# A change to a kernel

A Trainium2 kernel in raw Bass. Each change is traced through the code before it is run; then its result is given, and at the end why.

## The inputs

From the reference program:

~~~python
kernel_name = 'mk_cond_resid_d2_seqx_r4_496147'
_drawn_inputs = setup_inputs
def setup_inputs(seed: int=0):
    np.random.seed(seed)
    _w = jnp.asarray
    def _rec_inputs():
        import jax
        import jax.numpy as jnp
        _rk = jax.random.key(seed)
        x = 7.22e-05 + 1 * jax.random.normal(jax.random.fold_in(_rk, 1), (16, 256, 512), jnp.float32)
        _lenS = 256 - jax.random.randint(jax.random.fold_in(_rk, 7), (16,), 0, max(1, 256 // 4) + 1, jnp.int32)
        _lenS2 = 256 - jax.random.randint(jax.random.fold_in(_rk, 8), (16,), 0, max(1, 256 // 4) + 1, jnp.int32)
        cond_2048 = jax.random.bernoulli(jax.random.fold_in(_rk, 11), 0.5063, (16, 512)).astype(jnp.float32)
        return (x, cond_2048)
    x, cond_2048 = _rec_inputs()
    def _L0_cond_setup():
        import jax, jax.numpy as jnp
        import numpy as np
        NH = 8
        NEG = -1e+30
        key = jax.random.key(seed)
        k1, k2, k3, k4 = jax.random.split(key, 4)
        B, D, T = (4, 256, 512)
        x = jax.random.normal(k1, (B, D, T), dtype=jnp.float32)
        mask = jax.random.randint(k2, (B, T), 0, 2).astype(jnp.float32)
        lim = float(np.sqrt(6.0 / (D + D)))
        Wq = jax.random.uniform(k3, (D, D), dtype=jnp.float32, minval=-lim, maxval=lim)
        Wo = jax.random.uniform(k4, (D, D), dtype=jnp.float32, minval=-lim, maxval=lim)
        return {'x': x, 'mask': mask, 'Wq': Wq, 'Wo': Wo}
    _L0_cond_all = _L0_cond_setup()
    _L0_cond_in = {k: v for k, v in _L0_cond_all.items() if k in ('Wq', 'Wo')}
    del _L0_cond_all
    def _L1_cond_setup():
        import jax, jax.numpy as jnp
        import numpy as np
        import math
        D_MODEL = 256
        NUM_HEAD = 16
        NEG_INF = -1e+30
        key = jax.random.key(seed)
        k_x, k_m, k_q, k_k, k_v = jax.random.split(key, 5)
        B, C, T = (4, D_MODEL, 512)
        x = jax.random.normal(k_x, (B, C, T), dtype=jnp.float32)
        mask = (jax.random.uniform(k_m, (B, T)) < 0.9).astype(jnp.float32)
        limit = math.sqrt(6.0 / (C + C))
        Wq = jax.random.uniform(k_q, (C, C), minval=-limit, maxval=limit, dtype=jnp.float32)
        Wk = jax.random.uniform(k_k, (C, C), minval=-limit, maxval=limit, dtype=jnp.float32)
        Wv = jax.random.uniform(k_v, (C, C), minval=-limit, maxval=limit, dtype=jnp.float32)
        b = jnp.zeros((1,), dtype=jnp.float32)
        return {'x': x, 'mask': mask, 'Wq': Wq, 'Wk': Wk, 'Wv': Wv, 'b': b}
    _L1_cond_all = _L1_cond_setup()
    _L1_cond_in = {k: v for k, v in _L1_cond_all.items() if k in ('Wq', 'Wk', 'Wv', 'b')}
    del _L1_cond_all
    return {'x': x, 'cond_2048': cond_2048, 'L0_cond_Wq': _L0_cond_in['Wq'], 'L0_cond_Wo': _L0_cond_in['Wo'], 'L1_cond_Wq': _L1_cond_in['Wq'], 'L1_cond_Wk': _L1_cond_in['Wk'], 'L1_cond_Wv': _L1_cond_in['Wv'], 'L1_cond_b': _L1_cond_in['b']}
def setup_inputs(seed=0):
    import zlib
    import numpy as np
    out = dict(_drawn_inputs(seed))
    spreads = {}
    factors = {}
    for name, (base, spread) in spreads.items():
        noise = np.random.default_rng([zlib.crc32(name.encode()), seed]).standard_normal(out[name].shape)
        drawn = base * np.exp(spread * noise) if base else spread * noise
        out[name] = jnp.asarray(drawn.astype(out[name].dtype))
    for name, factor in factors.items():
        out[name] = (out[name] * factor).astype(out[name].dtype)
    return out
~~~

## The kernel

This version passes the check below. Parts that the changes do not touch are left out, as marked.

~~~python
from contextlib import ExitStack
import concourse.bass as bass
from concourse import mybir
F32 = mybir.dt.float32
F32R = mybir.dt.float32r
ALU = mybir.AluOpType
ACT = mybir.ActivationFunctionType
AX = mybir.AxisListType
P = 128
GROUP = 4
NEG = -1e30
PART = 32
MASK_ROW = 3 * PART
MAX_ROW = MASK_ROW + 2
def due(count):
    return not (isinstance(count, int) and count <= 0)
def build_layer(nc, layer, x_in, mask, bias, w_in, w_out, unit_rows, ident_in, x_out):
    B, D, T = x_in.shape
    C = D // P
    first = layer == 0
    H = 8 if first else 16
    DK = D // H
    G = H // GROUP
    KC = T // P
    QC = T // P
    RSCALE = float(DK) ** 0.5
    SCALE = 1.0 / RSCALE
    KINDS = ["Q"] if first else ["Q", "K"]
    MASKED = "Q" if first else "K"
    SOURCE = {"Q": "Q", "K": "K", "V": "Q" if first else "V"}
# ... lines 31 to 42 stand in the diff
        def sb(n, shape, dt=F32):
            return ctx.enter_context(nc.sbuf_tensor(name(n), shape, dt))
        def ps(n):
            return ctx.enter_context(nc.psum_tensor(name(n), [P, 512], F32))
        def sem(n):
            return ctx.enter_context(nc.semaphore(name(n)))
        def dram(n, shape):
            return nc.dram_tensor(name(n), shape, F32, kind="Internal").ap()
        parts_dram = {(k, p): dram(f"{k}{p}_parts", (B, D, T)) for k in KINDS for p in ("hi", "lo")}
        mask_rows = dram("mask_rows", (2, B, T))
        keep_rows = dram("keep_rows", (B, T))
        max_rows = dram("max_rows", (B * G, 32, P))
        sum_rows = dram("sum_rows", (B * G, GROUP, T))
        inv_rows = dram("inv_rows", (B * G, GROUP, T))
        q_tile = sb("q_tile", [P, 2, QSLOTS, T], F32R)
        k_tile = sb("k_tile", [P, 2, H, T], F32R)
        probs = sb("probs", [P, 2, GROUP, T])
        v_tile = sb("v_tile", [P, 2, KC, H, 32])
        x_tile = sb("x_tile", [P, C, T])
        x_hi = sb("x_hi", [P, 2, C, T], F32R)
        x_lo = sb("x_lo", [P, 2, C, T], F32R)
        mask_b = sb("mask_b", [P, T])
# ... lines 65 to 71 stand in the diff
        sums_flat = sb("sums_flat", [P, T // 32])
        inv_flat = sb("inv_flat", [P, T // 32])
        inv_sum = sb("inv_sum", [P, T])
        ident = sb("ident", [P, P])
        row_max = sb("row_max", [P, 2, GROUP * QC])
        max_split = sb("max_split", [P, 2 * GROUP * QC])
        max_t = sb("max_t", [2 * GROUP * QC, P])
        keep, mrow, mrow_hi, mrow_lo = (probs[0:B, 0, j] for j in range(4))
        bias_col = sb("bias_col", [B, 2])
        if first:
            w_o = sb("w_o", [P, C, D])
            ones = sb("ones", [P, 32])
            sums_sb = sb("sums_sb", [P, T])
            context = sb("context", [P, 2, C, T])
            resid = sb("resid", [P, C, T])
            x1 = sb("x1", [P, C, T])
        else:
            unit = sb("unit", [P, 2])
            y_tile = sb("y_tile", [P, G, T])
        s_bank = [ps("s0"), ps("s1")]
        st_bank = [ps("st0"), ps("st1")]
# ... lines 93 to 100 stand in the diff
        tiles_set = sem("tiles_set")
# ... lines 102 to 107 stand in the diff
        x_loaded = sem("x_loaded")
        mask_loaded = sem("mask_loaded")
        x_hi_done = sem("x_hi_done")
        x_split = sem("x_split")
        proj_full = {k: sem(f"proj_full_{k}") for k in ("V", "Q", "K", "O")}
        proj_read = {k: sem(f"proj_read_{k}") for k in ("V", "Q", "K", "O")}
        masked = sem("masked")
# ... lines 115 to 121 stand in the diff
        max_split_done = sem("max_split_done")
        maxt_full = sem("maxt_full")
        maxt_read = sem("maxt_read")
        maxt_stored = sem("maxt_stored")
        maxt_loaded = sem("maxt_loaded")
        st_full = sem("st_full")
        exp_done = sem("exp_done")
        pv_done = sem("pv_done")
# ... lines 130 to 140 left out
        RESID_LOADS = 1 if first else GROUP
        OUT_STORES = 1 if first else GROUP
# ... lines 143 to 150 left out
        def exists(n, ahead):
            return not isinstance(n, int) or n + ahead < B
        def max_units(n, par, g):
            for ahead, chunks in ((1, range(AHEAD, QC)), (2, range(AHEAD))):
                m, mp, mg = (n, par, g + ahead) if g + ahead < G else (n + 1, 1 - par, g + ahead - G)
                if g + ahead >= G and not exists(n, 1):
                    continue
                for qc in chunks:
                    for j in range(GROUP):
                        yield m, mp, mg, qc, j
        def first_units():
            for g, chunks in ((0, range(QC)), (1, range(AHEAD))):
                for qc in chunks:
                    for j in range(GROUP):
                        yield 0, 0, g, qc, j
        def units_of_step(n, par, g, c):
            per = GROUP * QC
            return list(max_units(n, par, g))[per * c // KC:per * (c + 1) // KC]
        def completes(u):
            return u[3] == QC - 1 and u[4] == GROUP - 1
        def unit_ahead(kind):
            return {"V": 1, "Q": 2, "K": 2, "O": -1}[kind]
        def unit_of_step(n, s):
            if s not in UNITS:
                return None
            kind, half = UNITS[s]
            m = n + unit_ahead(kind)
# ... lines 178 to 184 stand in the diff
        @block.sync
# ... lines 186 to 214 stand in the diff
                sp.wait_ge(hi_done[k], 2 * (n + 1))
                sp.dma_start(parts_dram[k, "hi"][n].rearrange("(c p) t -> p c t", p=P), hi[k][:].bitcast(F32)).then_inc(parts_stored[k], 16)
                sp.wait_ge(lo_done[k], 2 * (n + 1))
                sp.dma_start(parts_dram[k, "lo"][n].rearrange("(c p) t -> p c t", p=P), lo[k][:].bitcast(F32)).then_inc(parts_stored[k], 16)
            def store_max(m, mp, g):
                gg = m * G + g
                sp.wait_ge(maxt_read, gg + 1)
                sp.dma_start(max_rows[gg], max_t[:, :]).then_inc(maxt_stored, 16)
            def load_max(m, mp, g):
                gg = m * G + g
                sp.wait_ge(maxt_stored, 16 * (gg + 1))
                if first:
                    dst = q_tile[MAX_ROW:ROWS, mp, g * GROUP:(g + 1) * GROUP]
                    src = max_rows[gg].rearrange("(hl j c) p -> hl j (c p)", hl=2, j=GROUP)
                else:
                    dst = q_tile[MAX_ROW:ROWS, mp, g * 2:(g + 1) * 2]
                    src = max_rows[gg].rearrange("(hl j c) p -> hl j (c p)", hl=4, j=2)
                sp.dma_start(dst.bitcast(F32), src).then_inc(maxt_loaded, 16)
            def spread_sums(gg, gpar):
                if first:
                    sp.wait_ge(sums_read, gg + 1)
                    src = sums_sb[0:P:32]
                else:
                    sp.wait_ge(ctx_read, gg + 1)
                    src = ctx_sb[DK:P:32, gpar]
                sp.dma_start(sum_rows[gg], src).then_inc(sums_stored, 16)
# ... lines 241 to 245 left out
            def load_inv(gg):
                sp.wait_ge(inv_stored, 16 * (gg + 1))
                if due(gg):
                    sp.wait_ge(scaled, gg)
                sp.dma_start(inv_sum[:, :], inv_rows[gg].unsqueeze(1).broadcast_to([GROUP, 32, T])).then_inc(inv_loaded, 16)
            def load_resid(n):
                if first:
                    if due(n):
                        sp.wait_ge(proj_read["O"], 2 * n)
                    sp.dma_start(resid[:, :], x_in[n].rearrange("(c p) t -> p c t", p=P)).then_inc(resid_loaded, 16)
                else:
                    if due(n):
                        sp.wait_ge(out_stored, 16 * OUT_STORES * n)
                    else:
                        sp.wait_ge(y_set, 1)
                    src = x_in[n].rearrange("(g j r) t -> j r g t", j=GROUP, r=DK)
                    for j in range(GROUP):
                        sp.dma_start(y_tile[32 * j:32 * j + DK], src[j]).then_inc(resid_loaded, 16)
            def store_out(n):
                if first:
                    sp.wait_ge(proj_read["O"], 2 * (n + 1))
                    sp.dma_start(x_out[n].rearrange("(c p) t -> p c t", p=P), x1[:, :]).then_inc(out_stored, 16)
                else:
                    sp.wait_ge(added, G * (n + 1))
                    dst = x_out[n].rearrange("(g j r) t -> j r g t", j=GROUP, r=DK)
                    for j in range(GROUP):
                        sp.dma_start(dst[j], y_tile[32 * j:32 * j + DK]).then_inc(out_stored, 16)
            sp.dma_start(keep[:, :], mask).then_inc(consts_loaded, 16)
            sp.dma_start(bias_col[:, 0:1], bias.unsqueeze(0).broadcast_to([B, 1])).then_inc(consts_loaded, 16)
            sp.dma_start(ident[:, :], ident_in).then_inc(consts_loaded, 16)
            if first:
                sp.dma_start(w_o[:, :], w_out.rearrange("(c p) o -> p c o", p=P)).then_inc(consts_loaded, 16)
            else:
                sp.dma_start(unit[96:128, :], unit_rows).then_inc(consts_loaded, 16)
# ... lines 280 to 289 stand in the diff
            sp.dma_start(mask_rows[0], mrow_hi[:, :]).then_inc(mrow_stored, 16)
# ... lines 291 to 325 stand in the diff
                    if due(before + 1):
                        store_inv(before)
                    for u in ready:
# ... lines 329 to 342 stand in the diff
            load_inv(B * G - 1)
            if first:
                store_out(B - 2)
                load_resid(B - 1)
            store_out(B - 1)
            sp.wait_ge(out_stored, 16 * OUT_STORES * B)
        @block.gpsimd
        def _(pool):
            if first:
                pool.memset(ones[:, :], 1.0).then_inc(one_set, 1)
                pool.wait_ge(one_set, 1)
                pool.memset(q_tile[96:128].bitcast(F32), 1.0).then_inc(tiles_set, 1)
                pool.memset(k_tile[96:128].bitcast(F32), 1.0).then_inc(tiles_set, 1)
                pool.wait_ge(tiles_set, 2)
            else:
                pool.memset(v_tile[:, :], 1.0).then_inc(v_set, 1)
                pool.memset(y_tile[:, :], 0.0).then_inc(y_set, 1)
                pool.wait_ge(v_set, 1)
# ... lines 361 to 366 stand in the diff
                    pool.wait_ge(proj_read[k], 2 * n + half + 1)
                    pool.tensor_tensor(raw[k][:, half], raw[k][:, half], mask_b[:, :], ALU.mult).then_inc(masked, 1)
                    pool.wait_ge(masked, 2 * n + half + 1)
                pool.wait_ge(hi_done[k], 2 * n + half + 1)
                if due(n):
                    pool.wait_ge(parts_stored[k], 32 * n)
                pool.tensor_tensor(lo[k][:, half], raw[k][:, half], hi[k][:, half].bitcast(F32), ALU.subtract).then_inc(lo_done[k], 1)
            def scale_context(n, par, g):
                gg = n * G + g
                pool.wait_ge(ctx_read, gg + 1)
                if first:
                    if due(n - 1):
                        pool.wait_ge(proj_full["O"], 2 * (n - 1))
                    pool.wait_ge(inv_loaded, 16 * (gg + 1))
                    pool.tensor_tensor(context[:, par, g], ctx_sb[:, g % 2], inv_sum[:, :], ALU.mult).then_inc(scaled, 1)
                else:
                    pool.wait_ge(inv_loaded, 16 * (gg + 1))
                    pool.tensor_tensor(ctx_sb[:, g % 2], ctx_sb[:, g % 2], inv_sum[:, :], ALU.mult).then_inc(scaled, 1)
# ... lines 385 to 390 stand in the diff
            for k in KINDS:
                for half in range(2):
                    split_unit(k, half, 1)
# ... lines 394 to 399 stand in the diff
                    if g > 0:
                        scale_context(n, par, g - 1)
                    elif due(n):
                        scale_context(n - 1, 1 - par, G - 1)
            batches(pool, batch)
# ... lines 405 to 421 stand in the diff
                else:
                    act.wait_ge(proj_read[kind], 2 * n + half + 1)
                if due(n):
                    act.wait_ge(parts_stored[kind], 32 * n)
                act.activation(hi[kind][:, half], raw[kind][:, half], ACT.Copy).then_inc(hi_done[kind], 1)
            def read_max(m, g):
                gg = m * G + g
                act.wait_ge(maxt_full, gg + 1)
                if due(gg):
                    act.wait_ge(maxt_stored, 16 * gg)
                act.activation(max_t[:, :], maxt_bank[0:2 * GROUP * QC, 0:P], ACT.Copy).then_inc(maxt_read, 1)
            def read_context(gg, gpar):
                act.wait_ge(pv_done, KC * (gg + 1))
                if first:
                    if due(gg):
                        act.wait_ge(sums_stored, 16 * gg)
                    act.activation(sums_sb[:, :], ctx_bank[1][:, :], ACT.Copy).then_inc(sums_read, 1)
                if due(gg - 1):
                    act.wait_ge(scaled if first else added, gg - 1)
# ... lines 441 to 451 stand in the diff
                late = None
                for g in range(G):
                    done = [u for u in max_units(n, par, g) if completes(u)]
                    for c in range(KC):
                        step = n * STEPS + g * KC + c
                        for j in range(GROUP):
                            act.wait_ge(st_full, GROUP * step + j + 1)
                            if j == 0 and due(step - 1):
                                act.wait_ge(pv_done, step - 1)
                            act.activation(probs[:, (g * KC + c) % 2, j], st_bank[j % 2][:, :], ACT.Exp, scale=SCALE).then_inc(exp_done, 1)
# ... lines 462 to 464 left out
                        if c == 0 and due(n * G + g):
                            read_context(n * G + g - 1, (g - 1) % 2)
                        unit_here = unit_of_step(n, g * KC + c)
                        if unit_here and unit_here[0] == "V":
                            read_v(unit_here[1], unit_here[2], 1 - par)
                        elif unit_here and unit_here[0] in KINDS:
                            read_unit(*unit_here)
                            late = unit_here
                        if c == QC - AHEAD and done:
                            read_max(done[0][0], done[0][2])
                if late:
                    take_hi(*late)
            batches(act, batch)
            read_context(B * G - 1, (G - 1) % 2)
# ... lines 479 to 512 stand in the diff
                    dve.wait_ge(max_split_done, m * G + g - 1)
                dve.wait_ge(s_full, n + 1)
                col = j * QC + qc if first else (j % 2) * 2 * QC + (j // 2) * QC + qc
                dve.tensor_reduce(row_max[:, g % 2, col:col + 1], s_bank[j % 2][:, :], AX.X, ALU.max).then_inc(max_done, 1)
            def split_max(m, g):
                gg = m * G + g
                dve.wait_ge(max_done, GROUP * QC * (gg + 1))
                if due(gg):
                    dve.wait_ge(maxt_full, gg)
                outer = 1 if first else 2
                view = max_split[:, :].rearrange("p (o hl r) -> p hl o r", o=outer, hl=2)
                src = row_max[:, g % 2].rearrange("p (o r) -> p o r", o=outer)
                dve.tensor_scalar(view[:, 0].bitcast(F32R), src, -1.0, None, ALU.mult).then_inc(max_neg, 1)
                dve.wait_ge(max_neg, gg + 1)
                dve.scalar_tensor_tensor(out=view[:, 1].bitcast(F32R), in0=src, scalar=-1.0, in1=view[:, 0],
                                         op0=ALU.mult, op1=ALU.subtract).then_inc(max_split_done, 1)
            def invert_sums(gg):
                dve.wait_ge(sums_loaded, 16 * (gg + 1))
                if due(gg):
                    dve.wait_ge(inv_stored, 16 * gg)
                dve.reciprocal(inv_flat[:, :], sums_flat[:, :]).then_inc(inv_done, 1)
            def add_resid(half, n):
                dve.wait_ge(resid_loaded, 16 * (n + 1))
                dve.wait_ge(proj_full["O"], 2 * n + half + 1)
# ... lines 537 to 544 stand in the diff
                    split_max(m, g)
            def batch(n, par):
                for g in range(G):
                    for c in range(KC):
                        for u in units_of_step(n, par, g, c):
# ... lines 550 to 557 stand in the diff
                        if unit_here and unit_here[0] == "O":
                            add_resid(*unit_here[1:])
            batches(dve, batch)
            invert_sums(B * G - 1)
            if first:
                for half in range(2):
# ... lines 564 to 586 stand in the diff
                    if i == len(jobs) - 1:
                        done.then_inc(proj_full[kind], 1)
                    if (i + 1) * GROUP // len(jobs) > i * GROUP // len(jobs):
                        yield
# ... lines 591 to 598 stand in the diff
                          k_tile[0:MAX_ROW, mp, h], start=True, stop=True).then_inc(s_full, 1)
            def transpose_max(m, g):
                gg = m * G + g
                pe.wait_ge(max_split_done, gg + 1)
                if due(gg):
                    pe.wait_ge(maxt_read, gg)
                pe.matmul(maxt_bank[0:2 * GROUP * QC, 0:P], max_split[:, :], ident[:, :], start=True, stop=True).then_inc(maxt_full, 1)
            def scores_t(n, par, g, c, j):
                unit_no = GROUP * (n * STEPS + g * KC + c) + j
                h = g * GROUP + j
                if c == 0 and j == 0:
                    pe.wait_ge(maxt_loaded, 16 * (n * G + g + 1))
                if due(unit_no - 1):
                    pe.wait_ge(exp_done, unit_no - 1)
                pe.matmul(st_bank[j % 2][:, :], k_tile[0:ROWS, par, h, c * P:(c + 1) * P],
                          q_tile[0:ROWS, par, q_slot(h)], start=True, stop=True).then_inc(st_full, 1)
            def attend(n, par, g, c):
                step = n * STEPS + g * KC + c
                gg = n * G + g
                pe.wait_ge(exp_done, GROUP * (step + 1))
                if c == 0:
                    pe.wait_ge(proj_read["V"], 2 * (n + 1))
                    if due(gg if first else gg - 1):
                        pe.wait_ge(ctx_read, gg if first else gg - 1)
                    if first and due(gg):
                        pe.wait_ge(sums_read, gg)
                bank = ctx_bank[0 if first else g % 2]
                for j in range(GROUP):
                    last = pe.matmul(bank[32 * j:32 * j + 32, :], v_tile[:, par, c, g * GROUP + j],
                                     probs[:, (g * KC + c) % 2, j], start=c == 0, stop=c == KC - 1)
                if first:
                    for j in range(GROUP):
                        last = pe.matmul(ctx_bank[1][32 * j:32 * j + 32, :], ones[:, :],
# ... lines 632 to 649 stand in the diff
                        tenant[0] = (proj_read["O"], 2 * n - 2) if first else (proj_read["K"], 2 * (n + 1) + 2)
                for g in range(G):
                    pending = None
                    for c in range(KC):
                        units = units_of_step(n, par, g, c)
                        unit_here = unit_of_step(n, g * KC + c)
                        pieces = iter(())
                        if unit_here:
                            kind, half, m = unit_here
                            pieces = project(kind, half, m, 1 - par if kind in "VO" else par)
                        for j in range(GROUP):
                            for u in units[len(units) * j // GROUP:len(units) * (j + 1) // GROUP]:
                                scores(*u)
                                if completes(u):
                                    pending = (u[0], u[2])
                            scores_t(n, par, g, c, j)
                            if j == 1:
                                if c > 0:
                                    attend(n, par, g, c - 1)
                                elif g > 0:
                                    attend(n, par, g - 1, KC - 1)
                                elif due(n):
                                    attend(n - 1, 1 - par, G - 1, KC - 1)
                            if j > 0:
                                next(pieces, None)
                        for _ in pieces:
                            pass
# ... lines 677 to 680 left out
            attend(B - 1, 1, G - 1, KC - 1)
            if first:
                for half in range(2):
                    for _ in project("O", half, B - 1, 1):
                        pass
def build(nc, x, mask, wq0_t, wo0_t, wq1_t, wk1_t, wv1_t, bias, unit_rows, ident, out):
    x1 = nc.dram_tensor("x1_scratch", x.shape, F32, kind="Internal").ap()
    build_layer(nc, 0, x, mask, bias, {"Q": wq0_t}, wo0_t, None, ident, x1)
    build_layer(nc, 1, x1, mask, bias, {"Q": wq1_t, "K": wk1_t, "V": wv1_t}, None, unit_rows, ident, out)
def kernel(x, cond_2048, L0_cond_Wq, L0_cond_Wo, L1_cond_Wq, L1_cond_Wk, L1_cond_Wv, L1_cond_b):
# ... lines 691 to 709 left out
    args = [nc.dram_tensor(f"in_{k}", a.shape, F32, kind="ExternalInput").ap() for k, a in arrays.items()]
    args.append(nc.dram_tensor("out", arrays["x"].shape, F32, kind="ExternalOutput").ap())
# ... lines 712 to 714 left out
~~~

## The check

Each version is built for the chip and then run in the instruction-level simulator with its race detector on. The run must end, and the outputs must be finite and agree with the reference within bounds. A version can fail by a data race, a semaphore race, a deadlock, NaN or inf, wrong values, a read of memory that it has not written, or a refusal by the build. The simulator fills memory that was never written with NaN and refuses most reads of bytes that still belong to an earlier tile. The race detector takes semaphore waits and drains, with what follows from them, as order. Queue order serves between TensorE's matmuls and transposes, except in the row-tile case below; on another engine it does not order a compute instruction's write after an earlier compute instruction's read, whatever the distance. It also counts as data races, when nothing orders them, two engines on one PSUM bank and 32-partition quadrant, reads included; two matmuls from different row tiles of one tiling mode into one bank and quadrant; and two Pool instructions in which different Q7 cores both read or both write the same 16 partitions, the cores being counted from each operand's start partition. A wait on an engine's compute instruction covers its earlier compute instructions. Most reads of SBUF or PSUM bytes last written under another tensor's name are refused, padding included.

## Change 1, to the kernel above

~~~diff
--- before.py
+++ after.py
@@ -31,12 +31,14 @@
     QSLOTS = D // PART
     ROWS = MAX_ROW + (2 if first else 4)
     STEPS = G * KC
+    STACKS = 2
     AHEAD = 2 if first else 3
+    SPLIT_STEP = 0 if first else 3
     INV_STEP = KC - 2
     if first:
-        UNITS = {0: ("V", 0), 1: ("V", 1), 2: ("Q", 0), 3: ("Q", 1), STEPS - 2: ("O", 0), STEPS - 1: ("O", 1)}
+        UNITS = {4: ("V", 0), 5: ("V", 1), 2: ("Q", 0), 3: ("Q", 1), STEPS - 2: ("O", 0), STEPS - 1: ("O", 1)}
     else:
-        UNITS = {2 * i: (kind, i % 2) for i, kind in enumerate("VVQQKK")}
+        UNITS = {0: ("V", 0), 3: ("V", 1), 6: ("Q", 0), 8: ("Q", 1), 10: ("K", 0), 11: ("K", 1)}
     RAW_LOADS = 3 + (3 if first else 6) + 1 + (1 if first else 0)
     name = lambda s: f"l{layer}_{s}"
     with ExitStack() as ctx:
@@ -65,7 +67,7 @@
         raw = {k: sb(f"raw_{k}", [P, C, T]) for k in KINDS}
         hi = {k: sb(f"hi_{k}", [P, C, T], F32R) for k in KINDS}
         lo = {k: sb(f"lo_{k}", [P, C, T], F32R) for k in KINDS}
-        w_raw = sb("w_raw", [P, C, D])
+        w_raw = {k: raw[k][:, :, 0:D] if k in raw else sb(f"w_raw_{k}", [P, C, D])[:, :] for k in w_in}
         w_hi = {k: sb(f"w_hi_{k}", [P, C, D], F32R) for k in w_in}
         w_lo = {k: sb(f"w_lo_{k}", [P, C, D], F32R) for k in w_in}
         ctx_sb = sb("ctx_sb", [P, 2, T])
@@ -93,8 +95,9 @@
         ctx_bank = [ps("ctx0"), ps("ctx1")]
         proj_bank = ps("proj")
         maxt_bank = ps("maxt")
-        w_loaded = sem("w_loaded")
-        w_taken = sem("w_taken")
+        unit_bank = [proj_bank, ctx_bank[0]]
+        w_loaded = {k: sem(f"w_loaded_{k}") for k in w_in}
+        bias_added = sem("bias_added")
         w_half = sem("w_half")
         w_split = sem("w_split")
         consts_loaded = sem("consts_loaded")
@@ -102,6 +105,8 @@
         v_set = sem("v_set")
         y_set = sem("y_set")
         q_set = sem("q_set")
+        k_set = sem("k_set")
+        k_odd_set = sem("k_odd_set")
         one_set = sem("one_set")
         mrow_step = sem("mrow_step")
         mrow_stored = sem("mrow_stored")
@@ -115,7 +120,7 @@
         hi_done = {k: sem(f"hi_done_{k}") for k in KINDS}
         lo_done = {k: sem(f"lo_done_{k}") for k in KINDS}
         parts_stored = {k: sem(f"parts_stored_{k}") for k in KINDS}
-        stack_loaded = sem("stack_loaded")
+        stack_loaded = {(i, q): sem(f"stack{i}_{q}_loaded") for i in range(STACKS) for q in ("even", "odd")}
         s_full = sem("s_full")
         max_done = sem("max_done")
         max_neg = sem("max_neg")
@@ -178,7 +183,7 @@
             if isinstance(m, int) and not 0 <= m < B:
                 return None
             return kind, half, m
-        PROLOGUE = [(k, h, m) for m in (0, 1) for k in KINDS for h in range(2)] + [("V", h, 0) for h in range(2)]
+        PROLOGUE = [(k, h, m) for kinds, m in ((KINDS + ["V"], 0), (KINDS, 1)) for k in kinds for h in range(2)]
         def q_slot(h):
             return h if first else h // 2
         block = ctx.enter_context(nc.Block())
@@ -186,29 +191,32 @@
         def _(sp):
             def load_x(n, par):
                 sp.dma_start(x_tile[:, :], x_in[n].rearrange("(c p) t -> p c t", p=P)).then_inc(x_loaded, 16)
-            def load_stack(n, par):
+            def load_stack(n, par, part):
+                qs = slice(part * QSLOTS // STACKS, (part + 1) * QSLOTS // STACKS)
+                ks = slice(part * H // STACKS, (part + 1) * H // STACKS)
+                loaded = stack_loaded[part, ("even", "odd")[par]]
                 if due(n - 1):
-                    sp.wait_ge(pv_done, STEPS * (n - 1))
-                sp.dma_start(k_tile[MASK_ROW:MASK_ROW + 2, par].bitcast(F32),
-                             mask_rows[:, n].unsqueeze(1).broadcast_to([2, H, T])).then_inc(stack_loaded, 16)
+                    sp.wait_ge(st_full, GROUP * (STEPS * (n - 2) + STEPS * (part + 1) // STACKS))
+                sp.dma_start(k_tile[MASK_ROW:MASK_ROW + 2, par, ks].bitcast(F32),
+                             mask_rows[:, n].unsqueeze(1).broadcast_to([2, H // STACKS, T])).then_inc(loaded, 16)
                 for k in KINDS:
                     sp.wait_ge(parts_stored[k], 32 * (n + 1))
-                for row, part in enumerate(("hi", "lo", "hi")):
-                    sp.dma_start(q_tile[row * PART:(row + 1) * PART, par].bitcast(F32),
-                                 parts_dram["Q", part][n].rearrange("(s r) t -> r s t", r=PART)).then_inc(stack_loaded, 16)
-                for row, part in enumerate(("hi", "hi", "lo")):
+                for row, p in enumerate(("hi", "lo", "hi")):
+                    sp.dma_start(q_tile[row * PART:(row + 1) * PART, par, qs].bitcast(F32),
+                                 parts_dram["Q", p][n].rearrange("(s r) t -> r s t", r=PART)[:, qs]).then_inc(loaded, 16)
+                for row, p in enumerate(("hi", "hi", "lo")):
                     if first:
-                        sp.dma_start(k_tile[row * PART:(row + 1) * PART, par].bitcast(F32),
-                                     parts_dram["Q", part][n].rearrange("(s r) t -> r s t", r=PART)).then_inc(stack_loaded, 16)
+                        sp.dma_start(k_tile[row * PART:(row + 1) * PART, par, ks].bitcast(F32),
+                                     parts_dram["Q", p][n].rearrange("(s r) t -> r s t", r=PART)[:, ks]).then_inc(loaded, 16)
                     else:
-                        src = parts_dram["K", part][n].rearrange("(s two r) t -> two r s t", two=2, r=DK)
+                        src = parts_dram["K", p][n].rearrange("(s two r) t -> two r s t", two=2, r=DK)
                         dst = k_tile[:, par].bitcast(F32).rearrange("p (s two) t -> p two s t", two=2)
                         for odd in range(2):
                             at = row * PART + odd * DK
-                            sp.dma_start(dst[at:at + DK, odd], src[odd]).then_inc(stack_loaded, 16)
+                            sp.dma_start(dst[at:at + DK, odd, qs], src[odd][:, qs]).then_inc(loaded, 16)
                 if first:
-                    sp.dma_start(q_tile[MASK_ROW:MASK_ROW + 2, par].bitcast(F32),
-                                 keep_rows[n].unsqueeze(0).unsqueeze(0).broadcast_to([2, H, T])).then_inc(stack_loaded, 16)
+                    sp.dma_start(q_tile[MASK_ROW:MASK_ROW + 2, par, qs].bitcast(F32),
+                                 keep_rows[n].unsqueeze(0).unsqueeze(0).broadcast_to([2, H // STACKS, T])).then_inc(loaded, 16)
             def load_mask(n):
                 sp.dma_start(mask_b[:, :], mask[n].unsqueeze(0).broadcast_to([P, T])).then_inc(mask_loaded, 16)
             def store_parts(k, n):
@@ -280,10 +288,8 @@
             sp.dma_start(keep_rows, mask).then_inc(consts_loaded, 16)
             load_x(0, 0)
             load_mask(0)
-            for n, k in enumerate(w_in):
-                if n:
-                    sp.wait_ge(w_split, n)
-                sp.dma_start(w_raw[:, :], w_in[k].rearrange("(c p) o -> p c o", p=P)).then_inc(w_loaded, 16)
+            for k in w_in:
+                sp.dma_start(w_raw[k], w_in[k].rearrange("(c p) o -> p c o", p=P)).then_inc(w_loaded[k], 16)
             sp.wait_ge(x_split, 1)
             load_x(1, 1)
             sp.wait_ge(mrow_step, 4)
@@ -291,35 +297,50 @@
             sp.dma_start(mask_rows[1], mrow_lo[:, :]).then_inc(mrow_stored, 16)
             for k in KINDS:
                 store_parts(k, 0)
+            sp.wait_ge(mrow_stored, 32)
+            sp.wait_ge(consts_loaded, 16 * 5)
+            if first:
+                sp.wait_ge(tiles_set, 2)
+            else:
+                sp.wait_ge(q_set, 1)
+                sp.wait_ge(k_set, 2)
+            load_stack(0, 0, 0)
             sp.wait_ge(lo_done[MASKED], 2)
             load_mask(1)
+            load_stack(0, 0, 1)
             for k in KINDS:
                 store_parts(k, 1)
-            sp.wait_ge(mrow_stored, 32)
-            sp.wait_ge(consts_loaded, 16 * 5)
-            sp.wait_ge(tiles_set, 2)
-            if not first:
-                sp.wait_ge(q_set, 1)
-            load_stack(0, 0)
+            if first:
+                load_stack(1, 1, 0)
+            else:
+                sp.wait_ge(k_set, 3)
+                sp.wait_ge(k_odd_set, 1)
             store_max(0, 0, 0)
             load_max(0, 0, 0)
+            def parts_due(n, g):
+                for k in KINDS:
+                    if exists(n, 2) and max(s for s in UNITS if UNITS[s][0] == k) // KC + 1 == g:
+                        store_parts(k, n + 2)
             def batch(n, par):
                 if exists(n, 2):
                     sp.wait_ge(x_split, n + 2)
                     load_x(n + 2, par)
-                if exists(n, 1):
-                    load_stack(n + 1, 1 - par)
-                if exists(n, 2):
+                if first and exists(n, 2):
                     sp.wait_ge(lo_done[MASKED], 2 * (n + 2))
                     load_mask(n + 2)
-                if first and due(n - 1):
-                    store_out(n - 2)
-                if first and due(n):
-                    load_resid(n - 1)
                 for g in range(G):
                     before = n * G + g - 1
                     if due(before + 1):
                         spread_sums(before, (g - 1) % 2)
+                    if first and g == 0:
+                        if due(n - 1):
+                            store_out(n - 2)
+                        if due(n):
+                            load_resid(n - 1)
+                    if first and g == 1:
+                        parts_due(n, g)
+                        if exists(n, 2):
+                            load_stack(n + 2, par, 0)
                     ready = [u[:3] for u in max_units(n, par, g) if completes(u)]
                     for u in ready:
                         store_max(*u)
@@ -329,14 +350,19 @@
                         load_max(*u)
                     if due(before + 1):
                         load_inv(before)
-                    if not first and g == 1:
-                        if due(n):
-                            store_out(n - 1)
-                        load_resid(n)
-                    for k in KINDS:
-                        last = max(s for s in UNITS if UNITS[s][0] == k)
-                        if exists(n, 2) and last // KC + 1 == g:
-                            store_parts(k, n + 2)
+                    if first and g == 0 and exists(n, 1):
+                        load_stack(n + 1, 1 - par, 1)
+                    if not first:
+                        if g == 0 and exists(n, 2):
+                            sp.wait_ge(lo_done[MASKED], 2 * (n + 2))
+                            load_mask(n + 2)
+                        if g == 1:
+                            if due(n):
+                                store_out(n - 1)
+                            load_resid(n)
+                        parts_due(n, g)
+                        if g in (0, 2) and exists(n, 1):
+                            load_stack(n + 1, 1 - par, g // 2)
             batches(sp, batch)
             spread_sums(B * G - 1, (G - 1) % 2)
             store_inv(B * G - 1)
@@ -361,6 +387,9 @@
                 pool.wait_ge(y_set, 1)
                 pool.memset(q_tile[96:128].bitcast(F32), 1.0).then_inc(q_set, 1)
                 pool.wait_ge(q_set, 1)
+            def take_x_lo(n, par):
+                pool.wait_ge(x_hi_done, n + 1)
+                pool.tensor_tensor(x_lo[:, par], x_tile[:, :], x_hi[:, par].bitcast(F32), ALU.subtract).then_inc(x_split, 1)
             def split_unit(k, half, n):
                 if k == MASKED:
                     pool.wait_ge(mask_loaded, 16 * (n + 1))
@@ -385,6 +414,12 @@
                     pool.wait_ge(resid_loaded, 16 * RESID_LOADS * (n + 1))
                     pool.wait_ge(scaled, gg + 1)
                     pool.tensor_tensor(y_tile[:, g], ctx_sb[:, g % 2], y_tile[:, g], ALU.add).then_inc(added, 1)
+            take_x_lo(0, 0)
+            if not first:
+                pool.wait_ge(x_split, 1)
+                pool.memset(k_tile[0:96, 1].bitcast(F32), 0.0).then_inc(k_odd_set, 1)
+                pool.wait_ge(k_odd_set, 1)
+            take_x_lo(1, 1)
             for k in KINDS:
                 for half in range(2):
                     split_unit(k, half, 0)
@@ -394,6 +429,8 @@
             def batch(n, par):
                 for g in range(G):
                     for c in range(KC):
+                        if g == 0 and c == SPLIT_STEP and exists(n, 2):
+                            take_x_lo(n + 2, par)
                         unit_here = unit_of_step(n, g * KC + c)
                         if unit_here and unit_here[0] in KINDS:
                             split_unit(*unit_here)
@@ -405,17 +442,17 @@
             scale_context(B - 1, 1, G - 1)
         @block.scalar
         def _(act):
-            def read_unit(kind, half, n):
+            def read_unit(kind, half, n, at=0):
                 act.wait_ge(proj_full[kind], 2 * n + half + 1)
                 if due(n):
                     act.wait_ge(lo_done[kind], 2 * n)
-                act.activation(raw[kind][:, half], proj_bank[:, :], ACT.Copy).then_inc(proj_read[kind], 1)
-            def read_v(half, n, par):
+                act.activation(raw[kind][:, half], unit_bank[at][:, :], ACT.Copy).then_inc(proj_read[kind], 1)
+            def read_v(half, n, par, at=0):
                 act.wait_ge(proj_full["V"], 2 * n + half + 1)
                 if due(n - 1):
                     act.wait_ge(pv_done, STEPS * (n - 1))
                 act.activation(v_tile[:, par, 2 * half:2 * half + 2, :, 0:DK],
-                               proj_bank[:, :].rearrange("p (c h d) -> p c h d", c=2, h=H), ACT.Copy).then_inc(proj_read["V"], 1)
+                               unit_bank[at][:, :].rearrange("p (c h d) -> p c h d", c=2, h=H), ACT.Copy).then_inc(proj_read["V"], 1)
             def take_hi(kind, half, n):
                 if kind == MASKED:
                     act.wait_ge(masked, 2 * n + half + 1)
@@ -441,11 +478,11 @@
                 act.activation(ctx_sb[:, gpar], ctx_bank[0 if first else gpar][:, :], ACT.Copy).then_inc(ctx_read, 1)
             if not first:
                 act.wait_ge(v_set, 1)
-            for kind, half, n in PROLOGUE:
+            for i, (kind, half, n) in enumerate(PROLOGUE):
                 if kind == "V":
-                    read_v(half, n, 0)
+                    read_v(half, n, 0, i % 2)
                 else:
-                    read_unit(kind, half, n)
+                    read_unit(kind, half, n, i % 2)
                     take_hi(kind, half, n)
             read_max(0, 0)
             def batch(n, par):
@@ -479,34 +516,36 @@
         @block.vector
         def _(dve):
             for n, k in enumerate(w_in):
-                dve.wait_ge(w_loaded, 16 * (n + 1))
-                dve.tensor_copy(w_hi[k][:, :], w_raw[:, :]).then_inc(w_half, 1)
+                dve.wait_ge(w_loaded[k], 16)
+                dve.tensor_copy(w_hi[k][:, :], w_raw[k]).then_inc(w_half, 1)
                 dve.wait_ge(w_half, n + 1)
-                dve.tensor_tensor(w_lo[k][:, :], w_raw[:, :], w_hi[k][:, :].bitcast(F32), ALU.subtract).then_inc(w_split, 1)
+                dve.tensor_tensor(w_lo[k][:, :], w_raw[k], w_hi[k][:, :].bitcast(F32), ALU.subtract).then_inc(w_split, 1)
+            def take_x_hi(n, par):
+                dve.wait_ge(x_loaded, 16 * (n + 1))
+                if due(n - 1):
+                    dve.wait_ge(proj_full["V"], 2 * (n - 1))
+                dve.tensor_copy(x_hi[:, par], x_tile[:, :]).then_inc(x_hi_done, 1)
+            take_x_hi(0, 0)
+            take_x_hi(1, 1)
             dve.wait_ge(consts_loaded, 16 * 5)
             dve.tensor_scalar(bias_col[:, 1:2], bias_col[:, 0:1], 0.0 if first else RSCALE, None, ALU.mult).then_inc(mrow_step, 1)
             dve.tensor_scalar(mrow[:, :], keep[:, :], -NEG * RSCALE, NEG * RSCALE, ALU.mult, ALU.add).then_inc(mrow_step, 1)
             dve.wait_ge(mrow_step, 2)
             if not first:
                 dve.scalar_tensor_tensor(out=mrow[:, :], in0=keep[:, :], scalar=bias_col[:, 1:2], in1=mrow[:, :],
-                                         op0=ALU.mult, op1=ALU.add).then_inc(w_taken, 1)
-                dve.wait_ge(w_taken, 1)
+                                         op0=ALU.mult, op1=ALU.add).then_inc(bias_added, 1)
+                dve.wait_ge(bias_added, 1)
             dve.tensor_copy(mrow_hi[:, :].bitcast(F32R), mrow[:, :]).then_inc(mrow_step, 1)
             dve.wait_ge(mrow_step, 3)
             dve.tensor_tensor(mrow_lo[:, :].bitcast(F32R), mrow[:, :], mrow_hi[:, :], ALU.subtract).then_inc(mrow_step, 1)
             if not first:
-                dve.memset(k_tile[0:96].bitcast(F32), 0.0).then_inc(tiles_set, 1)
-                for odd in range(2):
-                    view = k_tile[96:128].rearrange("p q (s two) t -> p (q s) two t", two=2)
-                    last = dve.tensor_copy(view[:, :, odd], unit[96:128, odd:odd + 1].unsqueeze(2).broadcast_to([32, H, T]))
-                last.then_inc(tiles_set, 1)
-            def split_x(n, par):
-                dve.wait_ge(x_loaded, 16 * (n + 1))
-                if due(n - 1):
-                    dve.wait_ge(proj_full["V"], 2 * (n - 1))
-                dve.tensor_copy(x_hi[:, par], x_tile[:, :]).then_inc(x_hi_done, 1)
-                dve.wait_ge(x_hi_done, n + 1)
-                dve.tensor_tensor(x_lo[:, par], x_tile[:, :], x_hi[:, par].bitcast(F32), ALU.subtract).then_inc(x_split, 1)
+                for par in range(2):
+                    if par == 0:
+                        dve.memset(k_tile[0:96, par].bitcast(F32), 0.0).then_inc(k_set, 1)
+                    view = k_tile[96:128, par].rearrange("p (s two) t -> p s two t", two=2)
+                    for odd in range(2):
+                        last = dve.tensor_copy(view[:, :, odd], unit[96:128, odd:odd + 1].unsqueeze(2).broadcast_to([32, H // 2, T]))
+                    last.then_inc(k_set, 1)
             def maximum(m, g, qc, j):
                 n = ((m * G + g) * QC + qc) * GROUP + j
                 if qc == 0 and j == 0 and due(m * G + g - 1):
@@ -537,8 +576,6 @@
                 if due(n):
                     dve.wait_ge(out_stored, 16 * n)
                 dve.tensor_tensor(x1[:, half], proj_bank[:, :], resid[:, half], ALU.add).then_inc(proj_read["O"], 1)
-            split_x(0, 0)
-            split_x(1, 1)
             for m, mp, g, qc, j in first_units():
                 maximum(m, g, qc, j)
                 if completes((m, mp, g, qc, j)):
@@ -550,8 +587,8 @@
                             maximum(u[0], *u[2:])
                             if completes(u):
                                 split_max(u[0], u[2])
-                        if g == 0 and c == 0 and exists(n, 2):
-                            split_x(n + 2, par)
+                        if g == 0 and c == SPLIT_STEP and exists(n, 2):
+                            take_x_hi(n + 2, par)
                         if c == INV_STEP and due(n * G + g):
                             invert_sums(n * G + g - 1)
                         unit_here = unit_of_step(n, g * KC + c)
@@ -564,23 +601,24 @@
                     add_resid(half, B - 1)
         @block.tensor
         def _(pe):
-            tenant = [None]
-            def project(kind, half, n, par):
-                if tenant[0]:
-                    pe.wait_ge(*tenant[0])
-                tenant[0] = (proj_read[kind], 2 * n + half + 1)
+            tenant = [None, None]
+            def project(kind, half, n, par, at=0):
+                if tenant[at]:
+                    pe.wait_ge(*tenant[at])
+                tenant[at] = (proj_read[kind], 2 * n + half + 1)
+                bank = unit_bank[at]
                 if kind == "O":
                     pe.wait_ge(scaled, G * (n + 1))
-                    jobs = [(proj_bank[:, :], w_o[:, c, half * P:(half + 1) * P], context[:, par, c], c == 0, c == C - 1) for c in range(C)]
+                    jobs = [(bank[:, :], w_o[:, c, half * P:(half + 1) * P], context[:, par, c], c == 0, c == C - 1) for c in range(C)]
                 else:
                     pe.wait_ge(x_split, n + 1)
                     w = SOURCE[kind]
                     pairs = [(c, x, wp) for c in range(C) for x, wp in ((x_hi, w_hi[w]), (x_lo, w_hi[w]), (x_hi, w_lo[w]))]
                     if kind == "V":
-                        jobs = [(proj_bank[:, t * D:(t + 1) * D], x[:, par, c, (2 * half + t) * P:(2 * half + t + 1) * P], wp[:, c], i == 0, i == 3 * C - 1)
+                        jobs = [(bank[:, t * D:(t + 1) * D], x[:, par, c, (2 * half + t) * P:(2 * half + t + 1) * P], wp[:, c], i == 0, i == 3 * C - 1)
                                 for t in range(2) for i, (c, x, wp) in enumerate(pairs)]
                     else:
-                        jobs = [(proj_bank[:, :], wp[:, c, half * P:(half + 1) * P], x[:, par, c], i == 0, i == 3 * C - 1)
+                        jobs = [(bank[:, :], wp[:, c, half * P:(half + 1) * P], x[:, par, c], i == 0, i == 3 * C - 1)
                                 for i, (c, x, wp) in enumerate(pairs)]
                 for i, (out, lhs_t, rhs, start, stop) in enumerate(jobs):
                     done = pe.matmul(out, lhs_t, rhs, start=start, stop=stop)
@@ -591,8 +629,8 @@
             def scores(m, mp, g, qc, j):
                 n = ((m * G + g) * QC + qc) * GROUP + j
                 h = g * GROUP + j
-                if g == 0 and qc == 0 and j == 0:
-                    pe.wait_ge(stack_loaded, 16 * RAW_LOADS * (m + 1))
+                if g % (G // STACKS) == 0 and qc == 0 and j == 0:
+                    pe.wait_ge(stack_loaded[g * STACKS // G, ("even", "odd")[mp]], 8 * RAW_LOADS * (m - mp + 2))
                 if due(n - 1):
                     pe.wait_ge(max_done, n - 1)
                 pe.matmul(s_bank[j % 2][:, :], q_tile[0:MAX_ROW, mp, q_slot(h), qc * P:(qc + 1) * P],
@@ -632,18 +670,20 @@
                                          probs[:, (g * KC + c) % 2, j], start=c == 0, stop=c == KC - 1)
                 last.then_inc(pv_done, 1)
             pe.wait_ge(w_split, len(w_in))
+            for i, (kind, half, n) in enumerate(PROLOGUE):
+                for _ in project(kind, half, n, n % 2, i % 2):
+                    pass
+            if first:
+                pe.wait_ge(tiles_set, 2)
+            else:
+                pe.wait_ge(q_set, 1)
+                pe.wait_ge(k_set, 3)
+                pe.wait_ge(k_odd_set, 1)
             pe.wait_ge(consts_loaded, 16 * 5)
-            pe.wait_ge(tiles_set, 2)
-            if not first:
-                pe.wait_ge(q_set, 1)
-            for kind, half, n in PROLOGUE:
-                for _ in project(kind, half, n, n % 2):
-                    pass
             for u in first_units():
                 scores(*u)
-                if completes(u):
-                    transpose = u
             transpose_max(0, 0)
+            pe.wait_ge(*tenant[1])
             def batch(n, par):
                 if not isinstance(n, int) or n == B - 2:
                     if par == 0:
~~~

### Trace

1. Hunks in order.
 - Constants: STACKS=2, SPLIT_STEP 0 or 3, new UNITS steps.
 - `w_raw` becomes a dict that aliases `raw[k][:, :, 0:D]`; layer 1 keeps a separate V tensor.
 - `unit_bank = [proj_bank, ctx_bank[0]]`; `w_loaded` per weight; `bias_added`, `k_set`, `k_odd_set` are new.
 - `stack_loaded` becomes four semaphores, keyed by part and parity.
 - PROLOGUE is reordered to put V(0) before the m=1 units.
 - `load_stack` takes a part, slices slots and heads, and waits on `st_full` instead of `pv_done`.
 - SP prologue and batch: stack, mask, parts, resid and out transfers move.
 - Pool gains `take_x_lo` and the memset of `k_tile[0:96, 1]`.
 - ACT reads the prologue units from `unit_bank[at]`.
 - DVE: `take_x_hi` moves early; `k_tile` initialisation is per parity.
 - PE: two tenants, projections before the tile waits, new stack wait, closing wait on `tenant[1]`.

2. Weight alias. DMA writes `raw[k][:, :, 0:D]`, and DVE waits `w_loaded[k]` 16, reads it twice and raises `w_split`. Could ACT overwrite it in `read_unit` too early? ACT waits `proj_full`, and PE starts with `pe.wait_ge(w_split, len(w_in))`. The bytes carry the name `raw_k` throughout, so no foreign name is read. Layer 0 has only Q; in layer 1 Q and K alias and V has its own 2 KiB, the size of the old `w_raw`. Space does not grow.

3. Prologue banks. Layer 0 order: Q0(0), Q1(0), V0(0), V1(0), Q0(1), Q1(1), on banks 0,1,0,1,0,1. Layer 1 has ten units, also ending on bank 1. Each reuse waits the tenant, e.g. unit i=2 waits `proj_read[Q]` 1. ACT walks the same list with `i % 2`, so writer and reader agree. Does `attend(0)` write `ctx_bank[0]` while ACT still reads it? Its own `ctx_read` and `sums_read` waits are skipped by `due`, but `pe.wait_ge(*tenant[1])` waits `proj_read` 4 (Q or K), the last odd-bank read. That closes it. `tenant[0]` is at `proj_read` 3 and carries into batch 0 for `proj_bank`.

4. Tenant reset at par 0. In layer 0 the batch ends with step 7, O half 1 of m=(n-1)-1=n-2, count 2n-2, equal to `2 * n - 2`. In layer 1 the last unit is step 11, K half 1 of m=n+1, count 2(n+1)+2, again equal. The new UNITS keep both last units.

5. x split. `take_x_hi(n)` waits `proj_full["V"]` ≥ 2(n-1), i.e. V(n-2) is complete. For n=2 that is 2, V(0). Q and K of n-2 precede that V in PE order. Does Pool overwrite `x_lo` without a wait of its own? It waits `x_hi_done` n+1, and DVE raised that after waiting on V(n-2), so the reads are covered. `x_tile` is reloaded only after `x_split`, which follows both readers. Layer 0: split at step 0, Q at step 2; layer 1: split at step 3, Q at step 6. PE waits `x_split` n+1 for that unit. Both operands are SBUF, so Pool is legal, and the same kind of subtract into F32R exists in `split_unit`.

6. V moved to steps 4, 5 in layer 0. V(n+1) goes to `v_tile[1-par]`; `read_v` waits `pv_done` ≥ 8n, and the last `attend` of batch n-1 is issued in step 0 of batch n. In layer 1 V0 sits at step 0: that `attend` is issued at j=1 of the same step, before ACT needs it, and its exps belong to the prior step. No cycle. O at step 6 waits the V tenant, which ACT clears in step 5.

7. Stack counts. Layer 0 loads per part: 1 mask + 3 q + 3 k + 1 keep = 8 = RAW_LOADS. Layer 1: 1+3+6 = 10 = RAW_LOADS. Wait value `8 * RAW_LOADS * (m - mp + 2)`: m=0 gives 16R, m=1 with mp=1 gives 16R, m=2 gives 32R, m=3 gives 32R, m=15 gives 8R·16=128R. Each parity has 8 batches, so 16R·8=128R. Can another batch's increments meet the wait? Load n+2 on the same semaphore is issued after `st_full` for batch n, which PE reaches only past its wait for n. It cannot.

8. Slices. Layer 0: part 0 is heads and slots 0–3, group 0; part 1 is group 1. Layer 1: part 0 is heads 0–7, slots 0–3, groups 0 and 1. `q_slot(h)=h//2` gives slots 0–3 for heads 0–7. `dst[..., odd, qs]` names heads 2s+odd, matching `src[odd][:, qs]`, shape [16,4,512]. Broadcasts are [2,4,512] or [2,8,512], equal to the destinations. PE waits at g=0,1 in layer 0 and g=0,2 in layer 1, where each part starts.

9. Overwrite of the stacks. `st_full` ≥ 4(S(n-2)+S(part+1)/2). Layer 0, n=2, part 0: 16, exactly the scores_t of group 0 in batch 0. Part 1: 32, the whole batch. The `scores` of the same groups precede them on PE, and these matmuls are the readers of `q_tile` and `k_tile`; `attend` reads neither. So dropping `pv_done` loses no needed order.

10. Availability without a cycle, layer 0. Batch n g=0 issues scores of (n, g1) chunks 2,3 and (n+1, g0) chunks 0,1. Part 0 of n+1 comes from batch n-1 g=1, or for n=0 from the prologue. g=1 issues (n+1, g1), and part 1 was loaded at g=0 of batch n. At g=1 SP waits in `parts_due` for `hi_done`/`lo_done` of n+2, produced by Q at steps 2,3. The needed mask was loaded at batch start, the sums of the last group were already sent, and `load_inv(before)` of g=0 is past. The lines that place `take_hi(*late)` at a following step are left out; the printed end-of-batch `if late` bounds it, and Q at consecutive steps 2,3 is unchanged.

11. Layer 1. Part 0 of n+1 is loaded at g=0, needed first at g=2. Part 1 is loaded at g=2, needed at batch n+1 g=0 for (n+1, g2). Parts Q and K of n+2 are both stored at g=3 (8//4+1=3, 11//4+1=3), before the next batch's g=0. `load_mask(n+2)` at g=0 waits K's lo of n+1, from the previous batch, and is needed only at step 10.

12. `k_tile` initialisation, layer 1. DVE: memset par 0 (1), copies par 0 (2), copies par 1 (3). SP waits `k_set` 2 before any par 0 load, and `k_set` 3 plus `k_odd_set` before par 1 loads; PE waits all. The copy operands are both [32,8,512] and `unit` is covered by `consts_loaded` 80. On Pool, could the memset of `q_tile[96:128]` (cores counted from partition 96) clash with later full-width operations? `pool.wait_ge(q_set, 1)` separates them. The 96-row memset starts at 0, and is followed by its own wait.

13. Prologue order of SP. `load_stack(0,0,0)` now precedes `load_mask(1)`. Its waits: `parts_stored` 32 (needs only m=0 units), `mrow_stored` 32, `consts_loaded` 80, and the tile semaphores. DVE reaches `mrow_step` 4 after x(1), which SP loads on `x_split` 1 beforehand. Pool blocks on mask 1 only after all m=0 splits. No cycle. The mask rows alias `probs`; exps overwrite it only after `maxt_loaded`, past SP's `mrow_stored` wait.

14. Layer 0 `store_out(n-2)` and `load_resid(n-1)` come after `spread_sums`, which needs ACT at step 0 only. O(n-1) is at step 6, and `add_resid` waits `resid_loaded` and `out_stored`. This holds.

15. Every moved access found a wait that orders it, and no circular wait appeared. The riskiest are the borrowed `ctx_bank[0]`, closed by `pe.wait_ge(*tenant[1])`, and the earlier stack overwrite, closed by the `st_full` wait of `load_stack`. The left-out lines of ACT keep a small doubt. The forecast is that the version passes.

Verdict before the run: it passes the check (chance of passing: 88 in 100).

### Result

The version passed the check.

## Why change 1 passed

A near version failed with a semaphore race:

~~~text
SemaphoreRace: SP (I-96) increments semaphore 130:l0_stack0_loaded from 128 to 144 and is not ordered after PE (I-2568)'s wait for it >= 128, which can be met by SP (I-72) (incremented it to 16), SP (I-74) (incremented it to 32), SP (I-75) (incremented it to 48), SP (I-76) (incremented it to 64), SP (I-77) (incremented it to 80), SP (I-78) (incremented it to 96), SP (I-79) (incremented it to 112), SP (I-80) (incremented it to 128) and also by SP (I-74) (incremented it to 32), SP (I-75) (incremented it to 48), SP (I-76) (incremented it to 64), SP (I-77) (incremented it to 80), SP (I-78) (incremented it to 96), SP (I-79) (incremented it to 112), SP (I-80) (incremented it to 128) and this updat [cut]
~~~

From that version to this one (the hunks that bear on the fault; 5 others are left out):

~~~diff
--- before.py
+++ after.py
@@ -121,5 +121,5 @@
         lo_done = {k: sem(f"lo_done_{k}") for k in KINDS}
         parts_stored = {k: sem(f"parts_stored_{k}") for k in KINDS}
-        stack_loaded = [sem(f"stack{i}_loaded") for i in range(STACKS)]
+        stack_loaded = {(i, q): sem(f"stack{i}_{q}_loaded") for i in range(STACKS) for q in ("even", "odd")}
         s_full = sem("s_full")
         max_done = sem("max_done")
@@ -195,5 +195,5 @@
                 qs = slice(part * QSLOTS // STACKS, (part + 1) * QSLOTS // STACKS)
                 ks = slice(part * H // STACKS, (part + 1) * H // STACKS)
-                loaded = stack_loaded[part]
+                loaded = stack_loaded[part, ("even", "odd")[par]]
                 if due(n - 1):
                     sp.wait_ge(st_full, GROUP * (STEPS * (n - 2) + STEPS * (part + 1) // STACKS))
@@ -629,5 +631,5 @@
                 h = g * GROUP + j
                 if g % (G // STACKS) == 0 and qc == 0 and j == 0:
-                    pe.wait_ge(stack_loaded[g * STACKS // G], 16 * RAW_LOADS * (m + 1))
+                    pe.wait_ge(stack_loaded[g * STACKS // G, ("even", "odd")[mp]], 8 * RAW_LOADS * (m - mp + 2))
                 if due(n - 1):
                     pe.wait_ge(max_done, n - 1)
~~~

The easiest place to break was the early `load_stack(1, 1, 0)` in layer 0. For n=1, `if due(n - 1):` gives `due(0)`, which is false. Nothing therefore orders this load's increments after PE's wait for batch 0.

In the near version both batches used `stack_loaded[part]`. Layer 0 has RAW_LOADS = 3+3+1+1 = 8, so PE waited for 16·8 = 128. The message lists eight increments, SP I-72 and I-74 to I-80, reaching 128. It then names I-96, raising 128 to 144, as not ordered after PE I-2568. I-96 is likely the first DMA of `load_stack(1, 1, 0)`. Its increment could replace one of batch 0's eight, so PE could read a stack not fully landed.

This version picks `stack_loaded[part, ("even", "odd")[par]]`. PE waits `8 * RAW_LOADS * (m - mp + 2)`, which is 128 for m=0 and m=1 and 256 for m=2 and m=3, each on its own parity. The next load on a semaphore is n+2. It first waits `st_full` for the matching part of batch n, and PE issues those matmuls only past its stack wait for n.

The rule comes from the message: a wait must not be satisfiable by another set of increments. The Trainium skill's DMA page gives the same hazard on trn2 for two in-flight DMAs that share one semaphore.

The trace in hindsight. The forecast was right. Step 7 decided it: it asked whether another batch's increments could meet the wait, and closed it with `st_full` and the parity counts. Recounted, RAW_LOADS is 8 and 10, and m=15 gives 8R·16 = 128R, equal to eight loads of 16R. It did not mention that n=1 has no `st_full` wait, the case where the parity split carries the order.

Step 10 is loose: g=1 also issues (n+1, g0) chunks 2 and 3. It partly rested on left-out lines of ACT's late `take_hi`. The pass settles for the simulator that doubt and the borrowed `ctx_bank[0]` of step 3; the chip is not run.

To carry over. When a change lets the load of the next batch be issued before the consumer's wait for the current one, check that the two loads raise different semaphores, or that the later load waits for all of the earlier load's increments or on something past that consumer wait. Include the first batches, where a `due` guard removes the wait.
